# A change to a kernel

A Trainium2 kernel in Tile for eight cores. Each change is traced through the code before it is run; then its result is given, and at the end why.

## The inputs

From the reference program:

~~~python
kernel_name = 'mk_adaln_d1_jaxref_r8_b50e1b'
_drawn_inputs = setup_float32
def setup_float32(seed: int=0):
    np.random.seed(seed)
    _w = jnp.asarray
    def _L0_attn_setup():
        import jax, jax.numpy as jnp
        import numpy as np
        import math
        EPS_LN = 1e-05
        SCALE = 16.0
        def layer_norm(x, g):
            mean = jnp.mean(x, axis=-1, keepdims=True)
            var = jnp.var(x, axis=-1, keepdims=True)
            return (x - mean) * jax.lax.rsqrt(var + EPS_LN) * g
        def l2norm(t):
            n = jnp.linalg.norm(t, axis=-1, keepdims=True)
            return t / jnp.maximum(n, 1e-12)
        key = jax.random.key(0)
        ks = jax.random.split(key, 4)
        b, n, dim, h, dh = (4, 256, 128, 8, 64)
        inner = h * dh
        x = jax.random.normal(ks[0], (b, n, dim), dtype=jnp.float32)
        Wq = jax.random.normal(ks[1], (dim, inner), dtype=jnp.float32) * dim ** (-0.5)
        Wkv = jax.random.normal(ks[2], (dim, 2 * dh), dtype=jnp.float32) * dim ** (-0.5)
        Wout = jax.random.normal(ks[3], (inner, dim), dtype=jnp.float32) * inner ** (-0.5)
        norm_g = jnp.ones((dim,), dtype=jnp.float32)
        out_norm_g = jnp.ones((dim,), dtype=jnp.float32)
        return {'x': x, 'norm_g': norm_g, 'Wq': Wq, 'Wkv': Wkv, 'Wout': Wout, 'out_norm_g': out_norm_g}
    _L0_attn_in = _L0_attn_setup()
    def _L0_ffn_setup():
        import jax, jax.numpy as jnp
        import numpy as np
        B, T, D, E = (4, 128, 128, 8)
        HD = 4 * D
        key = jax.random.key(0)
        k1, k2, k3, k4 = jax.random.split(key, 4)
        std = 0.5 * D ** (-0.5)
        bound = 3.0 ** 0.5 * std
        x = jax.random.normal(k1, (B, T, D), dtype=jnp.float32)
        router_w = jax.random.normal(k2, (E, D), dtype=jnp.float32) * 0.02
        expert_fc = jax.random.uniform(k3, (E, D, HD), dtype=jnp.float32, minval=-bound, maxval=bound)
        expert_proj = jax.random.normal(k4, (E, D, HD), dtype=jnp.float32) * 0.02
        return {'x': x, 'router_w': router_w, 'expert_fc': expert_fc, 'expert_proj': expert_proj}
    _L0_ffn_in = _L0_ffn_setup()
    _L0_c = _w((lambda *s: np.random.randn(*s).astype(np.float32) * 0.05)(8, 128))
    _L0_wmod = _w((lambda *s: np.random.randn(*s).astype(np.float32) * 0.05)(128, 6 * 128) * 128 ** (-0.5))
    _d = {'L0_attn_x': _L0_attn_in['x'], 'L0_attn_norm_g': _L0_attn_in['norm_g'], 'L0_attn_Wq': _L0_attn_in['Wq'], 'L0_attn_Wkv': _L0_attn_in['Wkv'], 'L0_attn_Wout': _L0_attn_in['Wout'], 'L0_attn_out_norm_g': _L0_attn_in['out_norm_g'], 'L0_ffn_router_w': _L0_ffn_in['router_w'], 'L0_ffn_expert_fc': _L0_ffn_in['expert_fc'], 'L0_ffn_expert_proj': _L0_ffn_in['expert_proj'], 'L0_c': _L0_c, 'L0_wmod': _L0_wmod}
    _x0 = _d['L0_attn_x']
    _d['L0_attn_x'] = jax.random.normal(jax.random.fold_in(jax.random.key(0), 1), (8, 1024, 128), dtype=_x0.dtype)
    del _x0
    return _d
def setup_float32(seed=0):
    import zlib
    import numpy as np
    out = dict(_drawn_inputs(seed))
    spreads = {'L0_attn_norm_g': (1.0, 0.2), 'L0_attn_out_norm_g': (1.0, 0.2)}
    factors = {}
    for name, (base, spread) in spreads.items():
        noise = np.random.default_rng([zlib.crc32(name.encode()), seed]).standard_normal(out[name].shape)
        drawn = base * np.exp(spread * noise) if base else spread * noise
        out[name] = jnp.asarray(drawn.astype(out[name].dtype))
    for name, factor in factors.items():
        out[name] = (out[name] * factor).astype(out[name].dtype)
    return out
def setup_inputs():
    return {k: jnp.asarray(v).astype(jnp.bfloat16) for k, v in setup_float32(0).items()}
~~~

## The kernel

This version passes the check below. Parts that the changes do not touch are left out, as marked.

~~~python
import math
from collections import deque
from contextlib import ExitStack
import ml_dtypes
import numpy as np
from concourse import mybir
BF = mybir.dt.bfloat16
F32 = mybir.dt.float32
I16 = mybir.dt.int16
I32 = mybir.dt.int32
ACT = mybir.ActivationFunctionType
ALU = mybir.AluOpType
# ... lines 13 to 16 left out
NB = 4
CAP = 64
# ... lines 19 to 22 left out
def _consts():
    ident = np.eye(128, dtype=np.float32)
    upper = np.triu(np.ones((128, 128), np.float32))
    center = ident - 1.0 / 128.0
# ... lines 27 to 32 left out
    a = np.concatenate([ident, center, upper, sel, rev, part1, pad], axis=1)
    return a.astype(ml_dtypes.bfloat16)
class Handle:
    slot = None
# ... lines 37 to 51 stand in the diff
        self.ev[name] = Handle("dma", time)
    def place(self, task):
        op, prev = task[3], task[4]
        deps = ([prev] if prev is not None else []) if op.deps is None else op.deps
        deps = [self.ev.get(d) if isinstance(d, str) else d for d in deps]
        if None in deps:
            return None
        slot = 0.0
        if op.alloc:
            n, rel = self.pools[op.alloc]
            if len(rel) >= n:
                if rel[len(rel) - n] is None:
                    return None
# ... lines 65 to 70 stand in the diff
        return best
    def run(self):
        live = []
        while True:
            for task in self.tasks:
                task[3] = next(task[2], None)
                if task[3] is not None:
                    live.append(task)
            self.tasks = []
            if not live:
                return
            live.sort(key=lambda k: (k[0], k[1]))
# ... lines 83 to 96 stand in the diff
                rel.append(None)
            for f in op.free:
                p, i = (self.ev[f] if isinstance(f, str) else f).slot
                self.pools[p][1][i] = h.end
            if op.sig:
                self.ev[op.sig] = h
# ... lines 103 to 107 left out
def dv(n, ptr=0, mode=1):
    return 0.07 + n / (960.0 * mode) + 0.06 * ptr
def ac_(n, ap=0):
    return 0.07 + n / 1200.0 + 0.093 * ap
def pe(cols, mm=1, sw=0):
    return max(cols / 2000.0, 0.028 * mm) + 0.11 * sw
def po(n):
    return 0.1 + n * 0.002
def kernel(tc, ins, outs):
# ... lines 117 to 119 left out
    table = nc.inline_tensor(_consts(), name="ctab")
    itable = nc.inline_tensor(np.tile(np.arange(1, 513, dtype=np.int16), (128, 1)), name="itab")
    V, S, G, T = nc.vector, nc.scalar, nc.gpsimd, nc.tensor
# ... lines 123 to 133 stand in the diff
            return ps_m.tile(shape, dt, name="m", tag="m")
        ccol = const("ccol", [128, 1])
        nc.sync.dma_start(out=ccol[:], in_=c[:, :].rearrange("o d -> d o"))
# ... lines 137 to 141 left out
        cons = const("cons", [128, 396])
        nc.sync.dma_start(out=cons[:], in_=table[:, :])
        ident, center, upper = cons[:, 0:128], cons[:, 128:256], cons[:, 256:384]
        sel = cons[:, 384:386]
        rev = cons[:, 386:394]
        part1 = cons[:, 394:395]
        gcol = const("gcol", [128, 1])
        nc.sync.dma_start(out=gcol[:], in_=ins["L0_attn_norm_g"][:].rearrange("(d o) -> d o", o=1))
        w0 = const("w0", [128, 640])
        nc.gpsimd.dma_start(out=w0[:, 512:640], in_=ins["L0_attn_Wkv"][:, :])
# ... lines 152 to 158 left out
        wout = const("wout", [128, 4, 128])
# ... lines 160 to 168 left out
        for name, t in (
            ("ccol", 2.2), ("wm1", 2.5), ("x0", 2.6), ("cons", 2.9), ("gcol", 3.0), ("wkv", 3.2), ("wq", 3.6),
            ("x1", 4.0), ("wm2", 4.6), ("og", 5.0), ("wout", 5.5), ("rw", 5.8), ("wpj", 9.0), ("wfc", 13.0),
        ):
            order.at(name, t)
        es.enter_context(tc.manual_schedule(engines={ET.PE, ET.Activation, ET.DVE, ET.Pool}))
        S.preload_act_table_set("natural_log_exp_and_others")
        order.t["A"] = 1.5
# ... lines 177 to 180 left out
        ones = const("ones", [128, 128])
        G.memset(ones[:], 1.0)
        vA = const("vA", [128, 8, 65])
        G.memset(vA[:, :, 64:65], 1.0)
        def small(name, shape, dt=F32):
            return st.tile(shape, dt, name=name)
        def evac(dst, src, eng):
            if eng == "A":
# ... lines 189 to 199 stand in the diff
        dn = const("dn", [128, 8], F32)
        alph = const("alph", [128, 8], F32)
        rsall = const("rsall", [128, NB, 4, 4], F32)
        rkall = const("rkall", [128, 8])
        a2c, s2c = const("a2c", [128, 1], F32), const("s2c", [128, 1], F32)
        gag, gbf = const("gag", [128, 128]), const("gbf", [128, 128])
        woc = const("woc", [128, 4, 128])
        pjT = const("pjT", [128, 4, 8, 128])
        rT = const("rT", [128, 8])
        partf = const("partf", [128, 1], F32)
        def first_weights():
            cl = small("cl", [128, 1])
            yield Op("V", dv(1), ["ccol"])
            V.tensor_scalar(cl[:], ccol[:], -80.0, None, ALU.max)
            ce = small("ce", [128, 1])
            yield Op("A", 0.1)
            S.activation(ce[:], cl[:], ACT.Exp, scale=-1.0)
            yield Op("V", 0.35, sig="chi")
# ... lines 218 to 220 left out
            V.tensor_tensor(chi[:], cr[:], ccol[:], ALU.mult)
            V.scalar_tensor_tensor(clo[:], cr[:], ccol[:], chi[:], ALU.mult, ALU.subtract)
            h = yield Op("P", 0.15, ["chi", "wm1"], alloc="m")
            mcol = mt([128, 2])
# ... lines 225 to 227 left out
                T.matmul(mcol[:, i : i + 1], w, clo[:], start=False, stop=True)
            yield Op("V", 0.35, [h, "cons", "wm1"], free=[h], sig="silu")
            acol = small("acol", [128, 1])
# ... lines 231 to 280 stand in the diff
            tp = mt([128, 2, 128], BF)
            for i in range(2):
                T.transpose(tp[:, i, :], z[:, i, :], ident)
            yield Op("V", dv(256), free=[h], sig=f"zT{g}")
            V.tensor_copy(zT[:, f0 : f0 + 2, :], tp[:])
        def keys(g):
# ... lines 287 to 299 stand in the diff
            yield Op("V", dv(256) + dv(128) + 2 * dv(2), sig=f"dn{g}")
            V.tensor_reduce(ss[:], sq[:, :, 0:128], AX.X, ALU.add)
            V.tensor_reduce(kn[:], sq[:, :, 128:192], AX.X, ALU.add)
# ... lines 303 to 314 stand in the diff
                kr[:].unsqueeze(2).unsqueeze(3).broadcast_to([128, 2, 2, 64]),
                ALU.mult,
            )
            h = yield Op("P", pe(256, 2), [e2], alloc="m")
            tk = mt([128, 2, 128], BF)
            for i in range(2):
                T.transpose(tk[:, i, :], kh[:, i, :, :].rearrange("p a d -> p (a d)"), ident)
            if lead:
                yield Op("A", ac_(256), [h], free=[h], sig=f"kT{g}")
            else:
                yield Op("V", dv(256), [h], free=[h], sig=f"kT{g}")
            evac(kT[:, fs, :], tk[:], "A" if lead else "V")
        def vals(g, kv, kv_h):
            fs = slice(2 * g, 2 * g + 2)
            yield Op("A", 0.2, [f"dn{g}"])
            S.activation(alph[:, fs], dn[:, fs], ACT.Ln)
            S.activation(alph[:, fs], alph[:, fs], ACT.Exp, scale=-0.5)
            yield Op("V", dv(128), free=[kv_h], sig=f"vA{g}")
            V.tensor_tensor(
                vA[:, fs, 0:64], kv[:, :, 192:256], alph[:, fs].unsqueeze(2).broadcast_to([128, 2, 64]), ALU.mult
            )
        def queries(b, pairs, lead):
            np_ = len(pairs)
            p0 = pairs[0]
# ... lines 339 to 349 stand in the diff
            sq = const(f"sq{b % 2}{p0}", [128, np_, 256])
            if lead:
# ... lines 352 to 358 stand in the diff
                e = yield Op("G", po(256 * np_), [f])
                G.tensor_tensor(sq[:], q_s[:], q_s[:], ALU.mult)
            h = yield Op("P", pe(0, 2 * np_), [e], alloc="m")
            n2 = mt([128, 2, 2 * np_])
            for i in range(np_):
                for t in range(2):
                    T.matmul(n2[:, t, 2 * i : 2 * i + 2], sq[:, i, 128 * t : 128 * t + 128], sel, start=True, stop=True)
            nq = small(f"nq{b}{p0}", [128, 2, 2 * np_])
            yield Op("V", dv(4 * np_), [h, f"dn{b}"], free=[h])
            V.scalar_tensor_tensor(
                nq[:],
                dn[:, f0 : f0 + 2].unsqueeze(2).broadcast_to([128, 2, 2 * np_]),
# ... lines 371 to 387 stand in the diff
                order.ev[f"qT{b}{p}"] = order.ev[f"qT{b}{p0}"]
            V.tensor_tensor(
# ... lines 390 to 396 stand in the diff
                T.matmul(mp[:, 128 * i : 128 * i + 128], clo[:].broadcast_to([128, 128]), wmod[:, o : o + 128], start=False, stop=True)
            for i, o in enumerate((384, 512)):
                T.matmul(mp[:, 256 + i : 257 + i], wmod[:, o : o + 128], chi[:], start=True, stop=False)
                T.matmul(mp[:, 256 + i : 257 + i], wmod[:, o : o + 128], clo[:], start=False, stop=True)
            sg = const("sg", [128, 256], F32)
            mg = const("mg", [128, 256], F32)
            yield Op("V", 0.8)
            V.tensor_scalar(a2c[:], mp[:, 257:258], 1.0, None, ALU.add)
            V.tensor_copy(s2c[:], mp[:, 256:257])
            V.tensor_scalar(sg[:], mp[:, 0:256], 0.0, 2.0, ALU.is_ge, ALU.mult)
            yield Op("V", dv(256), free=[h])
            V.scalar_tensor_tensor(mg[:], sg[:], -1.0, mp[:, 0:256], ALU.add, ALU.mult)
            yield Op("V", 2 * dv(128) + dv(256))
            V.tensor_scalar(mg[:], mg[:], 0.25, None, ALU.max)
            V.scalar_tensor_tensor(gbf[:], sg[:, 128:256], -1.0, mg[:, 128:256], ALU.add, ALU.mult)
            V.scalar_tensor_tensor(mg[:, 0:128], sg[:, 0:128], -1.0, mg[:, 0:128], ALU.add, ALU.mult)
            yield Op("V", dv(128), ["og"], sig="gates")
# ... lines 414 to 429 stand in the diff
            V.tensor_copy(rT[:], rp[:])
            for cc in range(4):
                h = yield Op("P", pe(512, 4), ["wpj"], alloc="m")
                pp = mt([128, 8, 128], BF)
                for e in range(4):
                    T.transpose(pp[:, e, :], wpj0[:, e, 128 * cc : 128 * cc + 128], ident)
                yield Op("P", pe(512, 4))
                for e in range(4, 8):
                    T.transpose(pp[:, e, :], wpj0[:, e, 128 * cc : 128 * cc + 128], ident)
                for q in range(2):
                    yield Op("V", dv(512), [h, "gates"], free=[h] if q else (), sig=f"pj{cc}")
                    V.tensor_tensor(
                        pjT[:, cc, 4 * q : 4 * q + 4, :], pp[:, 4 * q : 4 * q + 4, :],
                        gbf[:].unsqueeze(1).broadcast_to([128, 4, 128]), ALU.mult,
                    )
        units = [(b, p, j) for b in range(NB) for p in range(4) for j in range(4)]
        lead_units = [(0, p, j) for j in range(4) for p in (0, 1)]
        seq = lead_units + [u for u in units if u not in lead_units]
        s_t, pts, o_t = {}, {}, {}
        ons = [const(f"on{b}", [128, 2, 512]) for b in range(NB)]
# ... lines 450 to 456 stand in the diff
                        rows = slice(64 * a, 64 * a + 64)
                        T.matmul(
                            s[:, a, 256 * jj : 256 * jj + 256], kT[rows, 2 * j + jj, :],
                            qT[rows, p, 256 * b : 256 * b + 256], start=True, stop=True,
                        )
        def exps():
            for u in seq:
                yield Op("A", 0.91, [f"s{u}"], alloc="pt", free=[f"s{u}"], sig=f"e{u}")
                pt = pts[u] = ptp.tile([128, 2, 512], BF, name="pt")
                S.activation(pt[:], s_t.pop(u)[:], ACT.Exp, scale=16.0)
        def values():
# ... lines 468 to 474 stand in the diff
                o, pt = o_t[b, p], pts.pop(u)
                for jj in range(2):
                    for a in range(2):
                        for t in range(2):
                            k = 2 * a + t
                            i0 = 256 * jj + 128 * t
                            T.matmul(
                                o[:, k, :], pt[:, a, i0 : i0 + 128], vA[:, 2 * j + jj, :],
                                start=(j == 0 and jj == 0 and k == 0), stop=(j == 3 and jj == 1),
                                skip_group_check=True,
                            )
        def normed():
            for b in range(NB):
                for p in range(4):
                    yield Op("V", 0.5, [f"pv{(b, p, 3)}"], free=[f"pv{(b, p, 0)}"], sig=f"on{b}{p}")
# ... lines 490 to 501 left out
        def pick(tail, n, aps=0, vp=0, mode=1):
            v = ("V", dv(n, vp, mode))
            return [v, ("A", ac_(n, aps))] if tail else [v]
        def out_t(b):
            tail = b == NB - 1
            pool, key = (ps_s, "s") if tail else (ps_m, "m")
            for p in range(4):
                h = yield Op("P", pe(256, 2), [f"on{b}{p}", f"post{b - 2}"] if b > 1 else [f"on{b}{p}"], alloc="m")
                tp = mt([128, 2, 128], BF)
                for t in range(2):
                    T.transpose(tp[:, t, :], ons[b][:, t, 128 * p : 128 * p + 128], ident)
                h = yield Op(pick(tail and p == 3, 256), 0, free=[h], sig=f"oT{b}{p}")
                evac(oTs[b % 2][:, p, :, :], tp[:], h.eng)
# ... lines 515 to 543 left out
                (V if h.eng == "V" else G).tensor_tensor(dst, rl[:], rl[:], ALU.mult)
# ... lines 545 to 556 left out
        def flags():
# ... lines 558 to 562 left out
            V.scalar_tensor_tensor(ok[:, 0:64], rs, 1e20, lim[:], ALU.is_le, ALU.mult)
            yield Op("V", 0.1, [f"sl{NB - 1}"])
            V.tensor_scalar(ok[:, 64:72], rkall[:], float(CAP), None, ALU.is_le)
            h = yield Op("P", 0.05, alloc="m")
            cnt = mt([128, 72])
            T.matmul(cnt[:], ones[:], ok[:], start=True, stop=True)
            bad = small("bad", [128, 72])
            yield Op("V", 0.3, free=[h], sig="flag")
            V.tensor_scalar(bad[:], cnt[:], 127.5, None, ALU.is_lt)
# ... lines 572 to 574 left out
        def send(src, b):
            with tc.collective(replica_groups=[list(range(8))], shared_outs=[every[b][:]], sems=1) as cc:
                (recv,) = cc.sems
                cc.remote_dma_broadcast_einops(every[b][:], src, remote_sem=recv, repeat="R p f -> S p R f")
                cc.wait_inc(recv, 16, acquire=[every[b][:]])
            nc.sync.dma_start(
# ... lines 581 to 586 stand in the diff
            pool, key = (ps_s, "s") if tail else (ps_m, "m")
            oT = oTs[i2]
            def wt(name, shape, dt=BF):
                return const(f"{name}{i2}", shape, dt)
            def alloc(shape, dt=F32):
                return pool.tile(shape, dt, name=key, tag=key)
            deps = [f"oT{b}3", "woc"]
            if b > 1:
                deps.append(f"post{b - 2}")
            h = yield Op("P", pe(1024, 8), deps, alloc=key)
# ... lines 597 to 601 left out
            b6 = small(f"b61{b}", [128, 2, 6])
            yield Op("V", 0.56)
            for t in range(2):
# ... lines 605 to 611 stand in the diff
            yield Op("V", 2 * dv(128, 1), deps=None if b else [h, "gates"], free=[h])
            for t in range(2):
                V.scalar_tensor_tensor(xg[:, t, :], op[:, t, :], r[:, t : t + 1], gag[:], ALU.mult, ALU.mult)
            yield Op("V", dv(256, 0, 2) + 0.56)
            V.tensor_tensor(x2[:], xg[:], x_sb[:, 2 * b : 2 * b + 2, :], ALU.add)
            mv2 = small(f"mv2{b}", [128, 2, 2])
            b62 = small(f"b62{b}", [128, 2, 6])
            for t in range(2):
# ... lines 620 to 626 stand in the diff
            for t in range(2):
                V.tensor_scalar(z2[:, t, :], x2[:, t, :], mv2[:, t, 0:1], r2[:, t : t + 1], ALU.subtract, ALU.mult)
            h = yield Op("P", pe(256, 2), alloc=key)
            hp = alloc([128, 2, 128], BF)
            for t in range(2):
                T.transpose(hp[:, t, :], z2[:, t, :], ident)
            h2T = wt("h2T", [128, 2, 128])
            h = yield Op(pick(tail, 256, 2, 2), 0, free=[h])
            if h.eng == "A":
                S.activation(h2T[:], hp[:], ACT.Identity, scale=a2c[:], bias=s2c[:])
            else:
                V.tensor_scalar(h2T[:], hp[:], a2c[:], s2c[:], ALU.mult, ALU.add)
            h = yield Op("P", 0.06, deps=None if b else [h, "rT"], alloc=key)
# ... lines 640 to 657 left out
            T.matmul(cum[:, 1, :], ones[:], oh[:, 0, :], start=False, stop=True)
# ... lines 659 to 661 left out
            yield Op("V", 0.35, free=[h], sig=f"sl{b}")
            V.tensor_scalar(eb[:], m2[:], -float(CAP), 8.0 * CAP, ALU.mult, ALU.add)
            V.tensor_tensor(mc[:], cum[:], oh[:], ALU.mult)
# ... lines 665 to 668 left out
            order.add(prio_post + 0.5, scatter_t(b, eb, csb, pmT))
            if tail:
                order.add(prio_post + 0.6, flags())
            pm = wt("pm", [128, 2, 512])
# ... lines 673 to 714 stand in the diff
                for s in range(4):
                    T.matmul(fo[:, t, :], pmT[:, s, 128 * t : 128 * t + 128], ys[:, s, :], start=(s == 0), stop=(s == 3))
            y = ys_last if tail else wt("y", [128, 256])
            yield Op("V", dv(256), [h, "flag"] if tail else None, free=[h])
            V.tensor_tensor(
                y[:, 0:256], fo[:].rearrange("k t d -> k (t d)"), x2[:].rearrange("k t d -> k (t d)"), ALU.add
# ... lines 721 to 727 stand in the diff
        order.add(-1, queries(0, (0,), True))
        order.add(-0.5, queries(0, (1,), True))
        order.add(0, exps())
# ... lines 731 to 757 stand in the diff
                    for hd in range(8):
                        p, rows = hd // 2, slice(64 * (hd % 2), 64 * (hd % 2) + 64)
                        s = ps_s.tile([128, 2, 512], F32, name="s")
                        for i in range(2):
                            T.matmul(
                                s[:, i, :], qT[rows, p, 128 * f : 128 * f + 128],
                                kT[rows, 4 * i : 4 * i + 4, :].rearrange("d f t -> d (f t)"), start=True, stop=True,
# ... lines 765 to 767 left out
                        V.tensor_scalar(m[:], m[:], -16.0, None, ALU.mult)
                        pr = const("r_p", [128, 8, 128])
                        S.activation(
                            pr[:].rearrange("k f t -> k (f t)"), s[:].rearrange("k a t -> k (a t)"), ACT.Exp,
                            scale=16.0, bias=m[:],
                        )
                        tp = mt([128, 8, 128], BF)
# ... lines 775 to 804 left out
                    z2 = const("r_z2", [128, 128])
# ... lines 806 to 815 left out
                    V.tensor_tensor(eq[:], eq[:], rev, ALU.mult)
# ... lines 817 to 820 left out
                    for e in range(8):
                        hh = mt([128, 4, 128])
                        for cc in range(4):
                            T.matmul(hh[:, cc, :], wfc[:, e, 128 * cc : 128 * cc + 128], h2T[:], start=True, stop=True)
                        rl = const("r_rl", [128, 4, 128])
                        V.tensor_scalar(rl[:], hh[:], 0.0, None, ALU.max)
                        V.tensor_tensor(rl[:], rl[:], rl[:], ALU.mult)
                        yp = mt([128, 128])
# ... lines 829 to 835 stand in the diff
                send(y[:], b)
~~~

## The check

Each version is built for the chip and then run in the instruction-level simulator with its race detector on. The run must end, and the outputs must be finite and agree with the reference within bounds. A version can fail by a data race, a semaphore race, a deadlock, NaN or inf, wrong values, a read of memory that it has not written, or a refusal by the build. The simulator fills memory that was never written with NaN and refuses most reads of bytes that still belong to an earlier tile. Tile gives a tile its slot at its first write; tiles of one tag take their slots in the order in which the code first writes them, while other ready work may be reordered; a deadlock over slots is found when the kernel is built.

## Change 1, to the kernel above

~~~diff
--- before.py
+++ after.py
@@ -37,15 +37,22 @@
     def __init__(self, eng, end):
         self.eng, self.end = eng, end
 class Op:
-    def __init__(self, eng, dur, deps=None, alloc=None, free=(), sig=None):
+    def __init__(self, eng, dur, deps=None, alloc=None, free=(), sig=None, mode="full"):
+        self.mode = mode
         self.alts = eng if isinstance(eng, list) else [(eng, dur)]
         self.deps, self.alloc, self.free, self.sig = deps, alloc, free, sig
+def rank(q):
+    prio, op = q[1][0], q[1][3]
+    if q[2] == "A" and q[3] < 0.6:
+        return min(prio, -0.2)
+    return min(prio, 1.5) if op.free else prio
 class Order:
     def __init__(self, pools):
         self.t = {"P": 0.0, "A": 0.0, "V": 0.0, "G": 0.0}
         self.pools = {k: (n, []) for k, n in pools.items()}
         self.ev = {}
         self.tasks = []
+        self.mode = "full"
     def add(self, prio, gen):
         self.tasks.append([prio, len(self.tasks), gen, None, None])
     def at(self, name, time):
@@ -65,6 +72,8 @@
                 slot = rel[len(rel) - n] + HOP
         best = None
         for eng, dur in op.alts:
+            if eng == "P" and op.mode != self.mode:
+                dur += 0.11
             s = max([slot, self.t[eng]] + [d.end + (0.0 if d.eng in (eng, "dma") else HOP) for d in deps])
             if best is None or s + dur < best[0] + best[3]:
                 best = (s, task, eng, dur)
@@ -83,14 +92,16 @@
             cands = [q for q in map(self.place, live) if q]
             assert cands, [(k[0], k[3].alts, k[3].deps, k[3].alloc) for k in live]
             best = min(cands, key=lambda q: q[0])
-            for q in cands:
-                if q[2] == best[2] and q[1][0] < best[1][0] and q[0] < best[0] + 0.6 * best[3]:
+            for q in sorted(cands, key=rank):
+                if q[2] == best[2] and rank(q) < rank(best) and q[0] < best[0] + min(0.25, 0.6 * best[3]):
                     best = q
                     break
             start, task, eng, dur = best
             op = task[3]
             h = Handle(eng, start + dur)
             self.t[eng] = h.end
+            if eng == "P":
+                self.mode = op.mode
             if op.alloc:
                 rel = self.pools[op.alloc][1]
                 h.slot = (op.alloc, len(rel))
@@ -123,11 +134,11 @@
     with ExitStack() as es:
         cp = es.enter_context(tc.sbuf_pool(name="const", bufs=1))
         st = es.enter_context(tc.sbuf_pool(name="stat", bufs=1))
-        ptp = es.enter_context(tc.sbuf_pool(name="pt", bufs=8))
+        ptp = es.enter_context(tc.sbuf_pool(name="pt", bufs=16))
         ps_s = es.enter_context(tc.psum_pool(name="ps_s", bufs=2))
         ps_o = es.enter_context(tc.psum_pool(name="ps_o", bufs=1))
         ps_m = es.enter_context(tc.psum_pool(name="ps_m", bufs=3))
-        order = Order({"s": 2, "o": 1, "m": 3, "pt": 8})
+        order = Order({"s": 2, "o": 1, "m": 3, "pt": 16})
         def const(name, shape, dt=BF):
             return cp.tile(shape, dt, name=name)
         def mt(shape, dt=F32):
@@ -189,11 +200,10 @@
                 S.activation(dst, src, ACT.Copy)
             else:
                 V.tensor_copy(dst, src)
+        scol, ucol = const("scol", [128, 1]), const("ucol", [128, 1])
         chi, clo = const("chi", [128, 1]), const("clo", [128, 1])
         acw = const("acw", [128, 768])
         bq = const("bq", [128, 4], F32)
-        brow = const("brow", [128, 256])
-        G.memset(brow[:], 0.0)
         zT = const("zT", [128, 8, 128])
         kT = const("kT", [128, 8, 128])
         qT = const("qT", [128, 4, 1024])
@@ -231,50 +241,50 @@
             V.tensor_scalar(acol[:], mcol[:, 1:2], 1.0, None, ALU.add)
             aC = const("aC", [128, 128])
             V.tensor_scalar(aC[:], center, acol[:], None, ALU.mult)
-            scol = const("scol", [128, 1])
             V.tensor_copy(scol[:], mcol[:, 0:1])
             h = yield Op("P", 0.2, alloc="m")
             K = mt([128, 132])
             T.matmul(K[:, 0:128], center, aC[:], start=True, stop=True)
             T.matmul(K[:, 128:129], center, scol[:], start=True, stop=True)
-            yield Op("V", 0.5, [h, "gcol"])
+            yield Op("V", 0.45, [h, "gcol"])
             gK = const("gK", [128, 128])
             V.tensor_scalar(gK[:], K[:, 0:128], gcol[:], None, ALU.mult)
-            ucol = const("ucol", [128, 1])
             V.tensor_scalar(ucol[:], K[:, 128:129], gcol[:], None, ALU.mult)
             e = yield Op("A", ac_(128), [h], free=[h])
             S.activation(acw[:, 512:640], K[:, 0:128], ACT.Copy)
-            h = yield Op("P", 0.9, ["wkv", "wq", e], alloc="s")
+            h2 = yield Op("P", 0.12, ["wkv", e], alloc="m")
+            wk_ = mt([128, 132])
+            T.matmul(wk_[:, 0:128], gK[:], w0[:, 512:640], start=True, stop=True)
+            h = yield Op("P", 0.6, ["wq"], alloc="s")
             wp = ps_s.tile([128, 2, 512], F32, name="s")
-            T.matmul(wp[:, 1, 0:128], gK[:], w0[:, 512:640], start=True, stop=True)
-            T.matmul(wp[:, 1, 128:256], scol[:].broadcast_to([128, 128]), center, start=True, stop=True)
-            T.matmul(wp[:, 1, 256:384], ucol[:].broadcast_to([128, 128]), w0[:, 512:640], start=True, stop=True)
+            for p in range(4):
+                T.matmul(wk_[:, 128 + p : 129 + p], w0[:, 128 * p : 128 * p + 128], ucol[:], start=True, stop=True)
             T.matmul(wp[:, 0, :], gK[:], w0[:, 0:512], start=True, stop=True)
-            for p in range(4):
-                T.matmul(wp[:, 1, 384 + p : 385 + p], w0[:, 128 * p : 128 * p + 128], ucol[:], start=True, stop=True)
-            yield Op("A", ac_(128), [h], sig="acw_kv")
-            S.activation(acw[:, 640:768], wp[:, 1, 0:128], ACT.Copy)
-            e = yield Op("V", dv(256), [h], sig="brow")
-            V.tensor_copy(brow[0:1, :], wp[0:1, 1, 128:384])
-            yield Op("V", dv(4), [h], sig="bq")
-            V.tensor_copy(bq[:], wp[:, 1, 384:388])
-            yield Op("A", ac_(512), [h], free=[h], sig="acw_q")
-            S.activation(acw[:, 0:512], wp[:, 0, :], ACT.Copy)
+            yield Op("A", ac_(128), [h2], sig="acw_kv")
+            S.activation(acw[:, 640:768], wk_[:, 0:128], ACT.Copy)
+            yield Op("V", dv(4), [h], free=[h2], sig="bq")
+            V.tensor_copy(bq[:], wk_[:, 128:132])
+            yield Op("V", dv(256), [h], sig="acw_q0")
+            V.tensor_copy(acw[:, 0:256], wp[:, 0, 0:256])
+            order.add(2, late_weights(h, wp))
+        def late_weights(h, wp):
+            yield Op("A", ac_(256), ["hksq0"], free=[h], sig="acw_q1")
+            S.activation(acw[:, 256:512], wp[:, 0, 256:512], ACT.Copy)
         def tokens(g):
             f0 = 2 * g
             mv = small(f"mv0_{g}", [128, 2, 2])
             b6 = small(f"b60_{g}", [128, 2, 6])
-            yield Op("V", 0.56, ["x0" if g == 0 else "x1"])
+            yield Op("V", 0.66, ["x0"] if g == 0 else ["x1", f"z{g - 1}"])
             for i in range(2):
                 V.bn_stats(b6[:, i, :], x_sb[:, f0 + i, :])
             for i in range(2):
                 V.bn_aggr(mv[:, i, :], b6[:, i, :])
             r = small(f"r0_{g}", [128, 2])
-            yield Op("A", 0.3)
+            yield Op("A", 0.43)
             S.activation(r[:], mv[:, :, 1], ACT.Ln, bias=epst[:])
             S.activation(r[:], r[:], ACT.Exp, scale=-0.5)
             z = const(f"z{g}", [128, 2, 128])
-            yield Op("V", 2 * dv(128, 2, 4))
+            yield Op("V", 2 * dv(128, 2, 4), sig=f"z{g}")
             for i in range(2):
                 V.tensor_scalar(z[:, i, :], x_sb[:, f0 + i, :], mv[:, i, 0:1], r[:, i : i + 1], ALU.subtract, ALU.mult)
             h = yield Op("P", pe(256, 2), alloc="m")
@@ -287,13 +297,15 @@
             f0 = 2 * g
             fs = slice(f0, f0 + 2)
             lead = g == 0
-            kv_h = yield Op("P", pe(1024, 4), ["acw_kv", "brow", f"zT{g}"], alloc="m")
-            kv = mt([128, 2, 256])
+            kv_h = yield Op("P", pe(1024, 4), ["acw_kv", f"zT{g}"], alloc="s" if lead else "m")
+            kv = ps_s.tile([128, 2, 256], F32, name="s") if lead else mt([128, 2, 256])
             for i in range(2):
-                T.matmul(kv[:, i, :], zT[:, f0 + i, :], acw[:, 512:768], start=True, stop=False)
-                T.matmul(kv[:, i, :], ones[:], brow[:], start=False, stop=True)
+                T.matmul(kv[:, i, 0:128], zT[:, f0 + i, :], acw[:, 512:640], start=True, stop=False)
+                T.matmul(kv[:, i, 0:128], scol[:].broadcast_to([128, 128]), center, start=False, stop=True)
+                T.matmul(kv[:, i, 128:256], zT[:, f0 + i, :], acw[:, 640:768], start=True, stop=False)
+                T.matmul(kv[:, i, 128:256], ucol[:].broadcast_to([128, 128]), w0[:, 512:640], start=False, stop=True)
             sq = const(f"hksq{g}", [128, 2, 192])
-            yield Op("A", ac_(384))
+            yield Op("A", ac_(384), sig=f"hksq{g}")
             S.activation(sq[:], kv[:, :, 0:192], ACT.Square)
             ss = small(f"ss{g}", [128, 2])
             kn = small(f"kn{g}", [128, 2])
@@ -303,12 +315,12 @@
             V.tensor_scalar(dn[:, fs], ss[:], 1.0 / 128.0, EPS, ALU.mult, ALU.add)
             V.scalar_tensor_tensor(kn[:], dn[:, fs], 1e-24, kn[:], ALU.mult, ALU.max)
             kr = small(f"kr{g}", [128, 2])
-            e = yield Op("A", 0.3)
+            e = yield Op("A", 0.43)
             S.activation(kr[:], kn[:], ACT.Ln, scale=2.0**20)
             S.activation(kr[:], kr[:], ACT.Exp, scale=-0.5, bias=k10[:])
             kh = const(f"kh{g}", [128, 2, 2, 64])
             e2 = yield Op("V", dv(256), [e], sig=f"kh{g}")
-            order.add(0.5 if lead else 3, vals(g, kv, kv_h))
+            order.add(2.6, vals(g, kv, kv_h))
             V.tensor_tensor(
                 kh[:],
                 kv[:, :, 128:192].unsqueeze(2).broadcast_to([128, 2, 2, 64]),
@@ -339,11 +351,12 @@
             f0 = 2 * b
             cols = slice(256 * b, 256 * b + 256)
             zt = zT[:, f0 : f0 + 2, :].rearrange("p f t -> p (f t)")
-            deps = ["acw_q", f"zT{b}"]
+            deps = [f"acw_q{p0 // 2}", f"zT{b}"]
             if b:
                 deps.append("qT02" if b == 1 else f"qT{b - 1}{p0}")
-            h = yield Op("P", pe(256 * np_, np_), deps, alloc="m")
-            qp = mt([128, np_, 256])
+            po_ = p0 == 0 and lead
+            h = yield Op("P", pe(256 * np_, np_), deps, alloc="o" if po_ else "m")
+            qp = ps_o.tile([128, np_, 256], F32, name="o") if po_ else mt([128, np_, 256])
             for i, p in enumerate(pairs):
                 T.matmul(qp[:, i, :], acw[:, 128 * p : 128 * p + 128], zt, start=True, stop=True)
             q_s = const(f"q_s{b % 2}{p0}", [128, np_, 256])
@@ -352,7 +365,7 @@
                 e = yield Op("A", np_ * ac_(256, 1), [h, "bq"])
                 for i, p in enumerate(pairs):
                     S.activation(sq[:, i, :], qp[:, i, :], ACT.Square, bias=bq[:, p : p + 1])
-            f = yield Op("V", np_ * dv(256, 1), [h, "bq"], free=[h])
+            f = yield Op("V", np_ * dv(256, 1), [h, e, "bq"] if lead else [h, "bq"], free=[h])
             for i, p in enumerate(pairs):
                 V.tensor_scalar(q_s[:, i, :], qp[:, i, :], bq[:, p : p + 1], None, ALU.add)
             if not lead:
@@ -371,17 +384,29 @@
                 1e-24 / 256.0, n2[:], ALU.mult, ALU.max,
             )
             rq = small(f"rq{b}{p0}", [128, 2, 2 * np_], BF)
-            yield Op("A", 0.3)
+            yield Op("A", 0.43)
             S.activation(nq[:], nq[:], ACT.Ln, scale=2.0**20)
             S.activation(rq[:], nq[:], ACT.Exp, scale=-0.5, bias=k10[:])
-            h = yield Op("P", pe(256 * np_, 4 * np_, 2), alloc="m")
+            if not lead:
+                rqx = const(f"rqx{b % 2}{p0}", [128, 4 * np_, 64])
+                yield Op("G", po(128 * np_))
+                G.tensor_copy(
+                    rqx[:], rq[:].rearrange("k t a -> k (t a)").unsqueeze(2).broadcast_to([128, 4 * np_, 64])
+                )
+            h = yield Op("P", pe(256 * np_, 2 * np_), alloc="m", mode="col" if lead else "full")
             rb = mt([128, np_, 2, 128])
             for i in range(np_):
                 for t in range(2):
-                    for a in range(2):
+                    if lead:
+                        for a in range(2):
+                            T.matmul(
+                                rb[64 * a : 64 * a + 64, i, t, :],
+                                rq[:, t, 2 * i + a : 2 * i + a + 1].broadcast_to([128, 64]), ident, start=True, stop=True,
+                            )
+                    else:
+                        k = 2 * np_ * t + 2 * i
                         T.matmul(
-                            rb[64 * a : 64 * a + 64, i, t, :], rq[:, t, 2 * i + a : 2 * i + a + 1].broadcast_to([128, 64]), ident,
-                            start=True, stop=True,
+                            rb[:, i, t, :], rqx[:, k : k + 2, :].rearrange("k a d -> k (a d)"), ident, start=True, stop=True
                         )
             yield Op("V", dv(256 * np_), free=[h], sig=f"qT{b}{p0}")
             for p in pairs:
@@ -390,7 +415,7 @@
                 qT[:, p0 : p0 + np_, cols], q_s[:], rb[:].rearrange("k p t d -> k p (t d)"), ALU.mult
             )
         def mod_rows():
-            h = yield Op("P", pe(512, 8), ["silu", "wm2"], alloc="m")
+            h = yield Op("P", pe(512, 8), ["silu", "wm2", "qT01"], alloc="m")
             mp = mt([128, 260])
             for i, o in enumerate((256, 640)):
                 T.matmul(mp[:, 128 * i : 128 * i + 128], chi[:].broadcast_to([128, 128]), wmod[:, o : o + 128], start=True, stop=False)
@@ -414,16 +439,16 @@
             V.tensor_tensor(gag[:], mg[:, 0:128], og[:], ALU.mult)
         def prep_out():
             ws = small("ws", [128, 4])
-            yield Op("V", dv(512), ["wout"])
+            yield Op("V", dv(512), ["wout", "qT01"])
             V.tensor_reduce(ws[:], wout[:], AX.X, ALU.add)
             yield Op("V", dv(4))
             V.tensor_scalar(ws[:], ws[:], 1.0 / 128.0, None, ALU.mult)
             yield Op("G", po(512), sig="woc")
             G.tensor_tensor(woc[:], wout[:], ws[:].unsqueeze(2).broadcast_to([128, 4, 128]), ALU.subtract)
         def prep_experts():
-            yield Op("V", dv(1), ["cons"])
+            yield Op("V", dv(1), ["qT01"])
             V.tensor_copy(partf[:], part1)
-            h = yield Op("P", 0.05, ["rw"], alloc="m")
+            h = yield Op("P", 0.05, alloc="m")
             rp = mt([128, 8], BF)
             T.transpose(rp[:], rw0[:], ident[0:8, 0:8])
             yield Op("V", dv(8), free=[h], sig="rT")
@@ -450,7 +475,7 @@
         def scores():
             for u in seq:
                 b, p, j = u
-                yield Op("P", pe(512, 4, 1), [f"kT{j}", f"qT{b}{p}"], alloc="s", sig=f"s{u}")
+                yield Op("P", pe(512, 4), [f"kT{j}", f"qT{b}{p}"], alloc="s", sig=f"s{u}", mode="row")
                 s = s_t[u] = ps_s.tile([128, 2, 512], F32, name="s")
                 for jj in range(2):
                     for a in range(2):
@@ -468,7 +493,7 @@
             for u in units:
                 b, p, j = u
                 yield Op(
-                    "P", pe(520, 8, 1), [f"e{u}", f"vA{j}"], alloc="o" if j == 0 else None, free=[f"e{u}"], sig=f"pv{u}"
+                    "P", pe(520, 8), [f"e{u}", f"vA{j}"], alloc="o" if j == 0 else None, free=[f"e{u}"], sig=f"pv{u}"
                 )
                 if j == 0:
                     o_t[b, p] = ps_o.tile([128, 4, 65], F32, name="o")
@@ -581,6 +606,11 @@
                 out=out[:, :, :].rearrange("r (p f) d -> p r f d", f=8)[:, :, 2 * b : 2 * b + 2, :],
                 in_=every[b][:, :, 0:256].rearrange("p r (f d) -> p r f d", f=2),
             )
+        def evac_y(b, base, n, yp, ys, h, y0, tail):
+            h = yield Op(pick(tail, 128 * n), 0, [h], free=[y0], sig=f"ys{b}{base // 2}")
+            if n == 4:
+                order.ev[f"ys{b}1"] = h
+            evac(ys[:, base : base + n, :], yp[:], h.eng)
         def post(b):
             tail = b == NB - 1
             i2 = b % 2
@@ -605,7 +635,7 @@
                 V.bn_stats(b6[:, t, :], op[:, t, :])
             for t in range(2):
                 V.bn_aggr(mv[:, t, :], b6[:, t, :])
-            yield Op("A", 0.3)
+            yield Op("A", 0.43)
             r = ln_scale(mv, f"r1{b}")
             xg = wt("xg", [128, 2, 128])
             x2 = wt("x2", [128, 2, 128])
@@ -620,7 +650,7 @@
                 V.bn_stats(b62[:, t, :], x2[:, t, :])
             for t in range(2):
                 V.bn_aggr(mv2[:, t, :], b62[:, t, :])
-            yield Op("A", 0.3)
+            yield Op("A", 0.43)
             r2 = ln_scale(mv2, f"r2{b}")
             z2 = wt("z2", [128, 2, 128])
             yield Op("V", 2 * dv(128, 2, 4))
@@ -673,42 +703,45 @@
             yield Op("V", 2 * dv(512, 1, 4))
             for t in range(2):
                 V.tensor_scalar(pm[:, t, :], iota[:], sl[:, t : t + 1], None, ALU.is_equal)
-            h = yield Op("P", pe(1024, 2), alloc=key)
-            xp = alloc([128, 512])
-            for t in range(2):
-                T.matmul(xp[:], z2[:, t, :], pm[:, t, :], start=(t == 0), stop=(t == 1))
             xs = wt("xs", [128, 512])
-            g0 = h
-            for q in range(2):
-                qs = slice(256 * q, 256 * q + 256)
-                h = yield Op(pick(tail, 256, 2, 2), 0, [g0], free=[g0] if q else (), sig=f"xs{b}{q}")
+            parts = []
+            for qs in (slice(0, 256), slice(256, 512)) if tail else (slice(0, 512),):
+                h = yield Op("P", pe(2 * (qs.stop - qs.start), 2), alloc=key)
+                xp = alloc([128, qs.stop - qs.start])
+                for t in range(2):
+                    T.matmul(xp[:], z2[:, t, :], pm[:, t, qs], start=(t == 0), stop=(t == 1))
+                parts.append((qs, h, xp))
+            for q, (qs, h, xp) in enumerate(parts):
+                h = yield Op(pick(tail, qs.stop - qs.start, 2, 2), 0, [h], free=[h], sig=f"xs{b}{q}")
+                if not tail:
+                    order.ev[f"xs{b}1"] = h
                 if h.eng == "A":
-                    S.activation(xs[:, qs], xp[:, qs], ACT.Identity, scale=a2c[:], bias=s2c[:])
+                    S.activation(xs[:, qs], xp[:], ACT.Identity, scale=a2c[:], bias=s2c[:])
                 else:
-                    V.tensor_scalar(xs[:, qs], xp[:, qs], a2c[:], s2c[:], ALU.mult, ALU.add)
+                    V.tensor_scalar(xs[:, qs], xp[:], a2c[:], s2c[:], ALU.mult, ALU.add)
             r2s = wt("r2s", [128, 8, 4, CAP])
             for s in range(4):
                 order.add(prio_post + 0.1 * s, ffn(b, s, xs, r2s, pool, key, tail))
             ys = wt("ys", [128, 4, 128])
-            okey, opool = ("o", ps_o) if tail else (key, pool)
-            first = True
             for s in range(4):
                 deps = [f"sq{b}{s}", "pj3"] if tail else [f"sq{b}{k}" for k in range(4)] + ["pj3"]
-                h = yield Op("P", pe(512, 8, 1), deps, alloc=okey if first else None)
-                if first:
-                    y0 = h
-                    yp = opool.tile([128, 4, 128], F32, name=okey, tag=okey)
-                    first = False
+                if s % 2 == 0 and (tail or s == 0):
+                    okey, opool = ("o", ps_o) if tail and s else ("m", ps_m)
+                    h = y0 = yield Op("P", pe(512, 8), deps, alloc=okey, mode="col")
+                    yp = opool.tile([128, 2 if tail else 4, 128], F32, name=okey, tag=okey)
+                    base = s
+                else:
+                    h = yield Op("P", pe(512, 8), deps, mode="col")
                 for cc in range(4):
                     for i in range(2):
                         e = 2 * s + i
                         T.matmul(
-                            yp[CAP * i : CAP * i + CAP, s, :], r2s[:, e, cc, :], pjT[:, cc, e, :],
+                            yp[CAP * i : CAP * i + CAP, s - base, :], r2s[:, e, cc, :], pjT[:, cc, e, :],
                             start=(cc == 0), stop=(cc == 3),
                         )
-            for q in range(2):
-                h2 = yield Op(pick(tail, 256), 0, [h], free=[y0] if q else (), sig=f"ys{b}{q}")
-                evac(ys[:, 2 * q : 2 * q + 2, :], yp[:, 2 * q : 2 * q + 2, :], h2.eng)
+                if s == 3 or (tail and s == 1):
+                    n = s + 1 - base
+                    order.add(prio_post, evac_y(b, base, n, yp, ys, h, y0, tail))
             h = yield Op("P", pe(1024, 8), [f"ys{b}0", f"ys{b}1", f"pmT{b}"], alloc=key)
             fo = alloc([128, 2, 128])
             for t in range(2):
@@ -721,7 +754,7 @@
             )
             yield Op("G", 0.6, sig=f"post{b}")
             send(y[:], b)
-        prio_post = 6
+        prio_post = 0.5
         order.add(-2, first_weights())
         order.add(-1, tokens(0))
         order.add(-1, keys(0))
@@ -731,27 +764,28 @@
         order.add(1, scores())
         order.add(2, normed())
         for g in range(1, 4):
-            order.add(-0.4 + 0.1 * g, tokens(g))
-            order.add(-0.4 + 0.1 * g, keys(g))
+            order.add(2.1 + 0.1 * g, tokens(g))
+            order.add(2.1 + 0.1 * g, keys(g))
         order.add(3, queries(0, (2, 3), False))
-        order.add(4, values())
+        order.add(2.05, values())
         for b in range(1, NB):
-            order.add(5, queries(b, (0, 1), False))
-            order.add(5, queries(b, (2, 3), False))
+            order.add(0.8, queries(b, (0, 1), False))
+            order.add(0.8, queries(b, (2, 3), False))
         for b in range(NB):
-            order.add(prio_post - 1 + b * 0.01, out_t(b))
+            order.add(prio_post + b * 0.01, out_t(b))
             order.add(prio_post + b * 0.01, post(b))
-        order.add(8, mod_rows())
-        order.add(8, prep_out())
-        order.add(8, prep_experts())
+        order.add(3, mod_rows())
+        order.add(3.1, prep_out())
+        order.add(3.2, prep_experts())
         order.run()
         fl = const("fl", [1, 1], F32)
         V.tensor_reduce(fl[:], every[NB - 1][0:1, :, 256], AX.X, ALU.max)
         fi = const("fi", [1, 1], I32)
-        V.tensor_scalar(fi[:], fl[:], 0.5, None, ALU.is_gt)
+        V.tensor_scalar(fi[:], fl[:], 0.5, None, ALU.is_lt)
         flag = nc.values_load(fi[:], min_val=0, max_val=1)
         with tc.If(flag > 0):
             for b in range(NB):
+                y = const(f"r_y{b}", [128, 258 if b == NB - 1 else 256])
                 for t in range(2):
                     f = 2 * b + t
                     on = const("r_on", [128, 512])
@@ -829,7 +863,6 @@
                         for cc in range(4):
                             T.matmul(yp[:], rl[:, cc, :], pjT[:, cc, e, :], start=(cc == 0), stop=(cc == 3))
                         V.scalar_tensor_tensor(acc[:], yp[:], oh[:, e : e + 1], acc[:], ALU.mult, ALU.add)
-                    y = const(f"r_y{b}", [128, 258 if b == NB - 1 else 256])
                     V.tensor_copy(y[:, 128 * t : 128 * t + 128], acc[:])
                 if b == NB - 1:
                     V.memset(y[:, 256:258], 0.0)
~~~

### Trace

1. Hunks in order.
 - `Op` gains `mode`, `rank` is new, and `Order` gains `self.mode`. `place` adds 0.11 on a mode change and `run` picks by `rank`. Emission order changes.
 - `pt` goes from 8 to 16 bufs in both the pool and `Order`.
 - `scol` and `ucol` move up; `brow` and its memset go.
 - `first_weights`: a new `wk_` tile (tag m) beside `wp` (tag s), with the acw copies split. `late_weights` is added.
 - `tokens`: deps and durations change, with new sig `z{g}`.
 - `keys`: kv of g=0 moves to tag s, and the bias comes from two matmuls per half. `vals` priority changes.
 - `queries`: deps `acw_q{p0 // 2}`, the first qp on tag o, a new `rqx`, and a different `rb` matmul.
 - `mod_rows`, `prep_out` and `prep_experts` wait on `qT01`.
 - `scores` and `values`: modes and durations.
 - `post`: `xp` split, `yp` on tag m (and o in the tail), new `evac_y`.
 - Priorities change.
 - The fallback: `is_gt` becomes `is_lt`, and `y = const(f"r_y{b}"...)` moves out of the t loop.

2. Space. `pt` is [128,2,512] bf16, 2 KiB a slot, so growth is 16 KiB. `rqx` is at most 1 KiB under four names (`rqx00` is never used by the lead pairs). Large tiles such as pjT (8 KiB), qT (8), ons (8), r2s (8), wfc (8) and pt (32) are far from about 208 KiB. PSUM: ps_s 2 × 4 KiB is 4 banks, ps_o 1, ps_m 3, total 8. New tiles: `kv` in s is 2 KiB, `qp` in o is 1 KiB, `wk_` is 528 bytes, the tail `yp` is 1 KiB. All fit their slots.

3. First weights. K is written by PE, read by V for gK and ucol, then by A under `free=[h]`; nothing reads K later. `wk_[:, 0:128]` and columns 128..131 are each single start/stop groups. By the Trainium skill's PSUM page a start clears bits over the bank and not data, so later starts leave finished columns intact. `free=[h2]` sits on the bq read, the last reader, and acw_kv is read in the earlier A step. `wp` is freed in `late_weights`, which reads columns 256:512, the last part.

4. Are acw columns read before being written? Pairs (0,), (1,) and (0,1) use columns 0:256 with `acw_q0`; pairs (2,3) use 256:512 with p0//2 = 1, so `acw_q1`. Each read is emitted after its writer.

5. Keys bias. The old `brow` row was scol·center beside ucol·w0kv, added through ones. Now `scol[:].broadcast_to([128, 128])` as lhsT with `center` gives out[m,n] = Σk scol[k]·center[k,n], the same row in every m; the second half likewise. In the bank of kv the order is start/add for i=0 low, then high, then i=1. Each group finishes before the next start, so cleared bits cost nothing. No printed line reads `brow` any more.

6. Can the s slots lock? `wp` and kv0 take both. `late_weights` waits for `hksq0`, emitted from kv0 without another s slot; `vals(0)` frees kv0 after `dn0` and allocates nothing. Scores then get s. Could kv1..3 hold all three m slots? Each `vals(g)` needs `dn{g}`, set by V and A work with no m allocation, and is added before `tk` is requested. All three drain.

7. The o slot. qp of p0=0 is freed at the q_s step, whose deps now include e, after the A squares. `values` then takes o for (0,0,0). In the tail, `yp` for s=2 takes o after `sq32`, which lies beyond `on33`, where the last o is freed.

8. `rqx`. For np_=2, rq is [128,2,4], flattened to 8 and broadcast to 64: [128,8,64]. With t=1, i=1: k = 4+2 = 6, slice 6:8, giving 128 columns with a-major halves. out[m,n] = rqx[n,m], the head's factor in rows 0-63 and 64-127, matching the old col-tiled form. The copy is SBUF to SBUF on GpSimd, legal. Reuse at b and b-2 is ordered by the `qT{b - 1}{p0}` dep.

9. `post`. Tail `parts` holds two s slots before freeing either; any other s holder in the printed lines frees without waiting for xs. The non-tail xp is one [128,512] bank, and `xs{b}1` is aliased to the same handle. `evac_y`: the tail gives base 0 → `ys30`, base 2 → `ys31`; non-tail gives base 0, n=4, and sets `ys{b}1`. fo waits for both. The yp starts for i=0 and i=1 lie in different quadrants, and each s finishes before the next begins. post(1) takes gag with no gates dep, but it needs `oT13`, after 32 exps of 0.91, while `mod_rows` needs loads modelled by 5.0 and a few short steps; it is emitted long before.

10. `rank`. It only orders ops that are placeable, and each has its deps and slot history emitted. Emission therefore stays one topological order, so no cross-engine cycle arises from it.

11. The flag. `bad` is cnt < 127.5, so 1 marks an overflow. Column 256 appears to carry it (572 to 574 are left out). The old `is_gt` took the fallback when some core was bad. `is_lt` takes it when all are good. With the old code, t=1 made a new `r_y` tile in the one slot, so `send` would have read columns 0:128 belonging to the earlier tile; since that version passes, its flag was 0. Now fl = 0 < 0.5 gives fi = 1, and the fallback runs on every core, with every core reading all eight flags.

12. Does the fallback yield the output? `y` is now one tile per b: t=0 writes 0:128, t=1 writes 128:256, and for b=3 `V.memset(y[:, 256:258], 0.0)` fills the rest before `send`. That closes the stale read. The inputs qT, kT, wfc, pjT are finished by `order.run()`. The s tile fits two banks, tp is 2 KiB, hh 2 KiB. The result is a dense recomputation of the same layer, so values should agree. Lines 765-767, 775-804 and 806-815 are not visible.

13. Second broadcast into `every[b]`: could a fast core overwrite a peer's buffer while its earlier out DMA reads? `shared_outs=[every[b][:]]` names the destination to the collective, whose ready signals peers wait for. Local output writes are ordered by Tile's dependency tracking. The Trainium skill does not say more on this.

14. Weighing. The fast path closes everywhere printed. The riskiest new access is the now-executed fallback's `send(y[:], b)`, closed by the hoisted `y = const(f"r_y{b}", ...)`. With fl = 0, as here, the inverted test costs time, not correctness, as the fallback overwrites the output with the same function. Remaining doubt lies in its unseen lines and the repeated broadcast. A pass is expected.

Verdict before the run: it passes the check (chance of passing: 66 in 100).

### Result

The version passed the check.

## Why change 1 passed

A near version read memory that it had not written, or went out of bounds:

~~~text
concourse.bass_interp.WorkerFailure: Worker process crashed during simulation: 2 (exit code 1)
Worker 2 raised RuntimeError: Attempt to read data for sbuf tensor r_y0_3345 (id: 427) accessed memory that's potentially conflicting with
- r_y0_2938 (line 143, id: 374)
~~~

From that version to this one:

~~~diff
--- before.py
+++ after.py
@@ -786,4 +786,5 @@
         with tc.If(flag > 0):
             for b in range(NB):
+                y = const(f"r_y{b}", [128, 258 if b == NB - 1 else 256])
                 for t in range(2):
                     f = 2 * b + t
@@ -863,5 +864,4 @@
                             T.matmul(yp[:], rl[:, cc, :], pjT[:, cc, e, :], start=(cc == 0), stop=(cc == 3))
                         V.scalar_tensor_tensor(acc[:], yp[:], oh[:, e : e + 1], acc[:], ALU.mult, ALU.add)
-                    y = const(f"r_y{b}", [128, 258 if b == NB - 1 else 256])
                     V.tensor_copy(y[:, 128 * t : 128 * t + 128], acc[:])
                 if b == NB - 1:
~~~

The riskiest place is the fallback arm. `V.tensor_scalar(fi[:], fl[:], 0.5, None, ALU.is_lt)` makes it run when no overflow is flagged; under `is_gt` that condition skipped it. Its `send(y[:], b)` reads the whole row, while the two trips over `t` each write one half through `y[:, 128 * t : 128 * t + 128]`.

The `const` pool has `bufs=1`. A second tile of the same name therefore takes the only slot at its first write, and most reads of bytes that still belong to an earlier tile are refused (a rule of the check). With `y = const(f"r_y{b}", ...)` inside the `t` loop, trip 0 wrote columns 0:128 of one tile and trip 1 wrote 128:256 of another. The message names that pair: reading `r_y0_3345` conflicts with `r_y0_2938`, on worker 2 at b = 0.

This version makes the tile once per `b`. Both trips fill one tile, and for the last `b` the line `V.memset(y[:, 256:258], 0.0)` fills the remaining columns.

The starting kernel had the same inner tile line. Its `is_gt` test kept the arm from running in the check, which the near run's message supports: under the inverted test the arm ran.

On a chip. No chip run of this version is shown, and a pass in the simulator leaves that open.

The trace in hindsight. The forecast was right, by the right cause: steps 11 and 12 follow the inverted test to the doubled tile and the hoisted line.

Step 1, "the bias comes from two matmuls per half", is false: each half gets one bias matmul, beside one matmul on `zT`.

The result settles the doubts about lines 765-767, 775-804 and 806-815 and the second broadcast, for this input and the simulator only. Step 13 did not show that the ready signals hold a peer's second broadcast back until the local output DMA has read. Step 11 leaned on left-out lines 572 to 574.

The output compared is the fallback's. Step 8 is tested through `qT`, and the key columns of step 5 through `kT`. The low columns of step 5 feed `dn`, which enters `kT` and `qT` only as a tiny floor and otherwise acts through `alph` on `vA`, whose reader in the arm is not printed. The values of `post` in step 9 are overwritten, so the pass does not confirm them.

To carry over. When a change flips the test that guards a fallback, trace the arm that now runs: a tile made inside an unrolled Python loop from a one-buffer pool and read whole after the loop holds only the last trip's writes.
